# A change to a kernel

A Trainium2 kernel in raw Bass. Each change is traced through the code before it is run; then its result is given, and at the end why.

## The inputs

From the reference program:

~~~python
kernel_name = 'mk_adj_ffn_d1_adj_r2_bff4db'
_drawn_inputs = setup_inputs
def setup_inputs(seed: int=0):
    np.random.seed(seed)
    _w = jnp.asarray
    def _rec_inputs():
        import jax
        import jax.numpy as jnp
        _gk = jax.random.key(seed)
        x = -0.0002928 + 1 * jax.random.normal(jax.random.fold_in(_gk, 1), (64, 128, 128), jnp.float32)
        _w = (1.0 + jnp.arange(128, dtype=jnp.float32)) ** (-0.5)
        _w = _w / _w.mean()
        _pij = jnp.clip(0.03125 * _w[:, None] * _w[None, :], 0.0, 1.0)
        _a = jax.random.uniform(jax.random.fold_in(_gk, 2), (64, 128, 128)) < _pij
        adj = _a.astype(jnp.int32)
        return (x, adj)
    x, adj = _rec_inputs()
    def _L0_gnn_setup():
        import jax, jax.numpy as jnp
        import numpy as np
        ALPHA = 0.2
        NEG_BIG = -9000000000000000.0
        key = jax.random.key(seed)
        k1, k2, k3, k4 = jax.random.split(key, 4)
        B, N, Fin, Fout = (8, 1024, 128, 128)
        h = jax.random.normal(k1, (B, N, Fin), dtype=jnp.float32)
        adj = jax.random.randint(k2, (B, N, N), 0, 2, dtype=jnp.int32)
        gain = 1.414
        limW = gain * np.sqrt(6.0 / (Fin + Fout))
        W = jax.random.uniform(k3, (Fin, Fout), dtype=jnp.float32, minval=-limW, maxval=limW)
        lima = gain * np.sqrt(6.0 / (2 * Fout + 1))
        a = jax.random.uniform(k4, (2 * Fout, 1), dtype=jnp.float32, minval=-lima, maxval=lima)
        return {'h': h, 'adj': adj, 'W': W, 'a': a}
    _L0_gnn_all = _L0_gnn_setup()
    _L0_gnn_in = {k: v for k, v in _L0_gnn_all.items() if k in ('W', 'a')}
    del _L0_gnn_all
    def _L0_ffn_setup():
        import jax, jax.numpy as jnp
        import numpy as np
        D_MODEL = 128
        N_EXPERTS = 16
        HIDDEN = 256
        SCALE = 0.02
        key = jax.random.key(seed)
        ks = jax.random.split(key, 5)
        x = jax.random.normal(ks[0], (4, 4096, D_MODEL), dtype=jnp.float32)
        gate_w = jax.random.normal(ks[1], (D_MODEL, N_EXPERTS), dtype=jnp.float32) * SCALE
        gate_b = jnp.zeros((N_EXPERTS,), dtype=jnp.float32)
        w1 = jax.random.normal(ks[2], (N_EXPERTS, D_MODEL, HIDDEN), dtype=jnp.float32) * SCALE
        w2 = jax.random.normal(ks[3], (N_EXPERTS, D_MODEL, HIDDEN), dtype=jnp.float32) * SCALE
        w3 = jax.random.normal(ks[4], (N_EXPERTS, HIDDEN, D_MODEL), dtype=jnp.float32) * SCALE
        return {'x': x, 'gate_w': gate_w, 'gate_b': gate_b, 'w1': w1, 'w2': w2, 'w3': w3}
    _L0_ffn_all = _L0_ffn_setup()
    _L0_ffn_in = {k: v for k, v in _L0_ffn_all.items() if k in ('gate_w', 'gate_b', 'w1', 'w2', 'w3')}
    del _L0_ffn_all
    return {'x': x, 'adj': adj, 'L0_gnn_W': _L0_gnn_in['W'], 'L0_gnn_a': _L0_gnn_in['a'], 'L0_ffn_gate_w': _L0_ffn_in['gate_w'], 'L0_ffn_gate_b': _L0_ffn_in['gate_b'], 'L0_ffn_w1': _L0_ffn_in['w1'], 'L0_ffn_w2': _L0_ffn_in['w2'], 'L0_ffn_w3': _L0_ffn_in['w3']}
def setup_inputs(seed=0):
    import zlib
    import numpy as np
    out = dict(_drawn_inputs(seed))
    spreads = {'L0_ffn_gate_b': (0.0, 0.8)}
    factors = {'L0_ffn_gate_w': 8.0, 'L0_ffn_w1': 8.0, 'L0_ffn_w2': 8.0, 'L0_ffn_w3': 8.0}
    for name, (base, spread) in spreads.items():
        noise = np.random.default_rng([zlib.crc32(name.encode()), seed]).standard_normal(out[name].shape)
        drawn = base * np.exp(spread * noise) if base else spread * noise
        out[name] = jnp.asarray(drawn.astype(out[name].dtype))
    for name, factor in factors.items():
        out[name] = (out[name] * factor).astype(out[name].dtype)
    return out
~~~

## The kernel

This version passes the check below. Parts that the changes do not touch are left out, as marked.

~~~python
from contextlib import ExitStack
import concourse.bass as bass
from concourse import mybir
F32 = mybir.dt.float32
F32R = mybir.dt.float32r
F16 = mybir.dt.float16
BF16 = mybir.dt.bfloat16
I32 = mybir.dt.int32
U32 = mybir.dt.uint32
ALU = mybir.AluOpType
ACT = mybir.ActivationFunctionType
AX_X = mybir.AxisListType.X
P = 128
EPS = 1e-5
ALPHA = 0.2
NEG_BIG = -9000000000000000.0
def gnn_moe_kernel(nc, x, adj, gnn_w, gnn_a, gate_w, gate_b, w1, w2, w3, out):
    B, N, D = x.shape
    E, _, H = w1.shape
    assert N == P and D == P and H == 2 * P and E == 16
    Q = 4
    GROUPS = B // Q
    TOKENS = B * N
    K = 2
    REGION = TOKENS + P
    assert REGION % P == 0
    NOWHERE = K * TOKENS
    ROW = D + 4
    U = 12
    TILES = -(-(K * TOKENS // P + E - 1) // U) * U
    COUNT_BASE = REGION // P
    rows_dram = nc.dram_tensor("dispatched_rows", [E * REGION + P, ROW], F32).ap()
    result_dram = nc.dram_tensor("expert_results", [K * TOKENS, D], F32).ap()
    ctx = ExitStack()
    with ctx:
        def sb(name, shape, dt):
            return ctx.enter_context(nc.sbuf_tensor(name, shape, dt))
        def sem(name):
            return ctx.enter_context(nc.semaphore(name))
        bank = [ctx.enter_context(nc.psum_tensor(f"bank{i}", [P, 512], F32)) for i in range(8)]
        hT_ps, z_ps, wh_ps, pT_ps, o_ps, h2T_ps, logit_ps, rank_ps = bank
        xT_ps, mlp_ps, gT_ps, y_ps = bank[0:2], bank[2:4], bank[4:6], bank[6:8]
        x_all = sb("x_all", [P, B * D], F32)
        W = 4 * H
        w12_split = sb("w12_split", [P, E * W], F32R)
        w12 = sb("w12", [P, 2, 2 * H], F32)
        w3s = sb("w3s", [P, E * 2 * D], F32)
        ident = sb("ident", [P, P], F32)
        ident_b = sb("ident_b", [P, P], BF16)
        before = sb("before", [P, P], F16)
# ... lines 51 to 54 left out
        eps_col = sb("eps_col", [P, 1], F32)
# ... lines 56 to 62 left out
        wa_rep = sb("wa_rep", [P, 2, P], F32)
        gate_ws = sb("gate_ws", [P, E], F32)
        bias_row = sb("bias_row", [1, Q, E], F32)
        adj_s = sb("adj_s", [P, 2, Q * N], I32)
        mask = sb("mask", [P, 2, Q * N], BF16)
        x_stats = sb("x_stats", [P, Q, 6], F32)
        x2_stats = sb("x2_stats", [P, Q, 6], F32)
        mv = sb("mv", [P, 2 * Q, 2], F32)
        lnv = sb("lnv", [P, 2 * Q], F32)
        rs0 = sb("rs0", [P, 2 * Q], F32)
        rs1 = sb("rs1", [P, 2 * Q], F32)
        rs2 = sb("rs2", [P, 2 * Q], F32)
        rstd = sb("rstd", [P, 2 * Q], F32)
        shift = sb("shift", [P, 2 * Q], F32)
        h = sb("h", [P, Q * D], F32)
        hT = sb("hT", [P, Q * N], F32)
        wh = sb("wh", [P, 2, Q * D], F32)
        relu_z = sb("relu_z", [P, Q * N], F32)
        neg_e = sb("neg_e", [P, Q * N], F32)
        neg_max = sb("neg_max", [P, 2, Q], F32)
        prob = sb("prob", [P, Q * N], F32)
# ... lines 84 to 87 left out
        exp_v = sb("exp_v", [P, Q * D], F32)
        pre = sb("pre", [P, Q * D], F32)
# ... lines 90 to 127 left out
        S = 4
        assert S * K * Q * D == E * 2 * D
        res = w3s[:, :].rearrange("p (s k n) -> p s k n", s=S, k=K)
        X_STARTS = [0, 1, 3]
        X_COUNTS = [1, 2, GROUPS - 3]
# ... lines 133 to 135 left out
        adj_in = [sem(f"adj_in{i}") for i in range(2)]
# ... lines 137 to 151 left out
        w12_hi_done = sem("w12_hi_done")
        w12_lo_done = sem("w12_lo_done")
        mask_done = sem("mask_done")
        stats_done = sem("stats_done")
        rs_done = sem("rs_done")
        h_done = sem("h_done")
        hT_done = sem("hT_done")
        hT_copied = sem("hT_copied")
        z_done = sem("z_done")
        wh_done = sem("wh_done")
        relu_done = sem("relu_done")
        wh_copied = sem("wh_copied")
        e_done = sem("e_done")
        prob_done = sem("prob_done")
        pT_done = sem("pT_done")
        pT_copied = sem("pT_copied")
        o_done = sem("o_done")
        v_done = sem("v_done")
        exp_done = sem("exp_done")
        x2_done = sem("x2_done")
# ... lines 172 to 180 left out
        ln_done = sem("ln_done")
        rs1_done = sem("rs1_done")
        rs2_done = sem("rs2_done")
        r_done = sem("r_done")
        rstd_done = sem("rstd_done")
# ... lines 186 to 188 left out
        pre_done = sem("pre_done")
# ... lines 190 to 218 left out
        def wait(eng, s, value):
            if not isinstance(value, int) or value > 0:
                eng.wait_ge(s, value)
        def wait_apart(eng, *counts):
            counts = [(s, n if isinstance(n, int) else eng.to_reg(n)) for s, n in counts]
            eng.wait_ge(pool_const, 2)
            for s, n in counts:
                wait(eng, s, n)
        def valid(n, end):
            return not isinstance(n, int) or 0 <= n < end
        def iterations(eng, body):
            for it in range(-1, 4):
                body(it, it % 2)
            with eng.Fori(0, (GROUPS - 6) // 2) as trip:
                body(trip * 2 + 4, 0)
                body(trip * 2 + 5, 1)
            for it in range(GROUPS - 2, GROUPS + 3):
                body(it, it % 2)
        def tiles(eng, body):
            body(-1, U - 2)
            body(-1, U - 1)
            for j in range(U):
                body(0, j)
            with eng.Fori(1, TILES // U - 1) as trip:
                for j in range(U):
                    body(trip, j)
            for j in range(U):
                body(TILES // U - 1, j)
            for j in range(2):
                body(TILES // U, j)
        def tile_at(trip, j, ahead):
            trip, j = trip + (j + ahead) // U, (j + ahead) % U
            return trip * U + j, trip, j
        def slot_sent(g, slot):
            return 8 * Q * (g - slot)
        def cols(t, g, n=Q * D):
            return t[:, bass.ds(g * n, n)]
        def fill_up(eng, first, end):
            ends = [eng.alloc_register(f"end{e}") for e in range(first, end)]
            eng.wait_ge(end_done, 1)
            eng.reg_load(ends, end_i[0:1, first:end])
            for reg in ends:
                row = eng.snap(reg, donate=True, min_val=0, max_val=E * REGION - P)
                eng.dma_start(rows_dram[bass.ds(row, P), :], zero_rows[:, :]).then_inc(filled, 16)
        block = ctx.enter_context(nc.Block())
        @block.sync
        def _(sp):
            x_v = x.rearrange("b n f -> n b f")
            adj_v = adj.rearrange("b n m -> n b m")
            def load_x(g):
                sp.dma_start(x_all[:, g * Q * D:(g + 1) * Q * D].rearrange("p (q f) -> p q f", q=Q),
                             x_v[:, g * Q:(g + 1) * Q, :]).then_inc(x_in[sum(g >= n for n in X_STARTS[1:])], 16)
            def load_weights(e, slot):
                wait(sp, w12_lo_done, e - 1)
                for w, column in ((w1, 0), (w2, H)):
                    sp.dma_start(w12[:, slot, column:column + H],
                                 w[bass.ds(e, 1), :, :].rearrange("e d h -> (e d) h")).then_inc(w12_in[slot], 16)
                sp.dma_start(w3s[:, bass.ds(e * (2 * D), 2 * D)].rearrange("p (c d) -> p c d", c=2),
                             w3[bass.ds(e, 1), :, :].rearrange("e (c p) d -> p (e c) d", c=2)).then_inc(w3_in, 16)
            def load_adj(g, slot):
                wait(sp, mask_done, g - 1)
                sp.dma_start(adj_s[:, slot, :].rearrange("p (q m) -> p q m", q=Q),
                             adj_v[:, bass.ds(g * Q, Q), :]).then_inc(adj_in[slot], 16)
            load_x(0)
            sp.dma_start(gw[:, :], gnn_w).then_inc(gnn_in, 16)
            sp.dma_start(a_col[:, :], gnn_a.rearrange("(k f) o -> f (k o)", k=2),
                         allow_slow_non_contiguous=True).then_inc(gnn_in, 16)
            load_adj(0, 0)
            load_x(1)
# ... lines 288 to 308 left out
            def load_rows(trip, j):
                first = sp.value_load(table_r[j:j + 1, bass.ds(trip, 1)], min_val=0, max_val=E * REGION)
                wait(sp, y_out[j], trip * 16)
                sp.dma_start(rows[:, j, :], rows_dram[bass.ds(first, P), :]).then_inc(rows_in[j], 16)
            for j in range(U):
                load_rows(0, j)
# ... lines 315 to 320 left out
            def load_res(g, s):
                wait(sp, sum_done, g - S + 1)
                for k in range(K):
                    sp.dma_start(res[:, s, k, :].rearrange("p (q d) -> p q d", q=Q),
                                 res_v[:, k, bass.ds(g * Q, Q), :]).then_inc(res_in[s], 16)
            for s in range(S):
                load_res(s, s)
# ... lines 328 to 332 left out
        def _(pool):
# ... lines 334 to 346 left out
            nc.gpsimd.iota(count[:, :], [[COUNT_BASE, E]], base=0, channel_multiplier=0,
                           allow_small_or_imprecise_dtypes=True).then_inc(pool_const, 1)
            def scatter(g, slot):
                wait_apart(pool, (pos_done, g + 1),
                           (pay1_done, g + 1))
                for k in range(K):
                    for q in range(Q):
                        nc.gpsimd.indirect_dma_start(
                            out=rows_dram, out_offset=bass.IndirectOffsetOnAxis(
                                ap=pos[:, slot, k, q:q + 1].bitcast(U32), axis=0),
                            in_=pay[:, slot, k, q, :], in_offset=None,
                        ).then_inc(scattered[slot][k], 16)
# ... lines 359 to 361 left out
            def send_y(trip, j):
                wait_apart(pool, (y_copied, trip * U + (j + 1)))
                nc.gpsimd.indirect_dma_start(
                    out=result_dram, out_offset=bass.IndirectOffsetOnAxis(
                        ap=rows[:, j, D:D + 1].bitcast(U32), axis=0),
                    in_=y[:, j, :], in_offset=None, bounds_check=NOWHERE - 1, oob_is_err=False,
                ).then_inc(y_out[j], 16)
# ... lines 369 to 377 left out
        def _(pe):
            pe.wait_ge(pool_const, 2)
            pe.wait_ge(gnn_in, 32)
            nc.tensor.transpose(hT_ps[:, 0:P], gw[:, :], ident[:, :]).then_inc(gwT_done, 1)
            pe.wait_ge(gwT_copied, 1)
            pe.wait_ge(a_spread, 1)
            for k in range(2):
                last = nc.tensor.matmul(z_ps[:, k * P:(k + 1) * P], gwT[:, :], a_rep[:, k, :], start=True, stop=True)
            last.then_inc(wa_done, 1)
            pe.wait_ge(wa_copied, 1)
            def body(it, s):
                g = it - 2
                if valid(g, GROUPS):
                    pe.wait_ge(pT_copied, g + 1)
                    pe.wait_ge(wh_copied, g + 1)
                    wait(pe, v_done, g)
                    for q in range(Q):
                        last = nc.tensor.matmul(o_ps[:, q * D:(q + 1) * D], probT[:, q * N:(q + 1) * N],
                                                wh[:, s, q * D:(q + 1) * D], start=True, stop=True)
                    last.then_inc(o_done, 1)
                g = it
                if valid(g, GROUPS):
                    pe.wait_ge(h_done, g + 1)
                    wait(pe, hT_copied, g)
                    for q in range(Q):
                        last = nc.tensor.transpose(hT_ps[:, q * N:(q + 1) * N], h[:, q * D:(q + 1) * D], ident[:, :])
                    last.then_inc(hT_done, 1)
                g = it - 3
                if valid(g, GROUPS):
                    pe.wait_ge(pay0_done, g + 1)
                    wait(pe, h2T_copied, g)
                    for q in range(Q):
                        last = nc.tensor.transpose(h2T_ps[:, q * N:(q + 1) * N], pay[:, 1 - s, 0, q, 0:D], ident[:, :])
                    last.then_inc(h2T_done, 1)
                g = it - 1
                if valid(g, GROUPS):
                    pe.wait_ge(prob_done, g + 1)
                    wait(pe, pT_copied, g)
                    for q in range(Q):
                        last = nc.tensor.transpose(pT_ps[:, q * N:(q + 1) * N], prob[:, q * N:(q + 1) * N], ident[:, :])
                    last.then_inc(pT_done, 1)
                g = it
                if valid(g, GROUPS):
                    pe.wait_ge(hT_copied, g + 1)
                    wait(pe, e_done, g)
                    nc.tensor.matmul(z_ps[:, :], wa_rep[:, 1, :], hT[:, :], start=True, stop=False,
                                     skip_group_check=True)
                g = it - 3
                if valid(g, GROUPS):
                    if isinstance(g, int) and g == 0:
                        pe.wait_ge(gate_in, 16 * (1 + Q))
                    pe.wait_ge(h2T_copied, g + 1)
                    wait(pe, logit_copied, g)
                    nc.tensor.matmul(logit_ps[:, 0:Q * E], ones_row[:, :], bias_row[:, :, :], start=True, stop=False,
                                     skip_group_check=True)
                    for q in range(Q):
                        last = nc.tensor.matmul(logit_ps[:, q * E:(q + 1) * E], h2T[:, q * N:(q + 1) * N],
                                                gate_ws[:, :], start=False, stop=(q == Q - 1), skip_group_check=True)
                    last.then_inc(logit_done, 1)
                g = it
                if valid(g, GROUPS):
                    pe.wait_ge(mask_done, g + 1)
                    for q in range(Q):
                        nc.tensor.matmul(z_ps[:, q * N:(q + 1) * N], hT[:, q * N:(q + 1) * N], wa_rep[:, 0, :],
                                         start=False, stop=False, skip_group_check=True)
                    nc.tensor.matmul(z_ps[:, :], ident_b[:, :], mask[:, s, :], start=False, stop=True,
                                     skip_group_check=True).then_inc(z_done, 1)
                if valid(g, GROUPS):
                    wait(pe, wh_copied, g)
                    for q in range(Q):
                        last = nc.tensor.matmul(wh_ps[:, q * D:(q + 1) * D], hT[:, q * N:(q + 1) * N], gw[:, :],
                                                start=True, stop=True)
                    last.then_inc(wh_done, 1)
                g = it - 3
                if valid(g, GROUPS):
# ... lines 453 to 465 left out
            pe.wait_ge(pos_done, GROUPS)
            nc.tensor.matmul(rank_ps[:, 0:E], ones_h[:, :], count[:, :], start=True, stop=True).then_inc(total_done, 1)
            pe.wait_ge(tab_done, 1)
            for k in range(2):
                last = nc.tensor.transpose(logit_ps[0:U, k * P:(k + 1) * P], tab3[:, k, :], ident[:, :])
            last.then_inc(tabT_done, 1)
            pe.wait_ge(table_done, 1)
            pe.wait_ge(w12_lo_done, E)
            pe.wait_ge(w3_in, 16 * E)
            expert_reg = [pe.alloc_register(f"expert{j}") for j in range(U)]
            expert = {}
            def load_expert(trip, j):
                pe.reg_load(expert_reg[j], table_e[j:j + 1, bass.ds(trip, 1)])
            def read_expert(j):
                expert[j] = pe.snap(expert_reg[j], min_val=0, max_val=E - 1)
            load_expert(0, 0)
            def tile(trip, j):
                n, tr, m = tile_at(trip, j, 2)
                if valid(n, TILES):
                    pe.wait_ge(rows_in[m], tr * 16 + 16)
                    nc.tensor.transpose(xT_ps[m % 2][:, 0:P], rows[:, m, 0:D], ident[:, :]).then_inc(xT_done, 1)
                n, tr, m = tile_at(trip, j, -2)
                if valid(n, TILES):
# ... lines 489 to 518 left out
        def _(act):
            nc.scalar.preload_act_table_set("natural_log_exp_and_others")
            act.wait_ge(gwT_done, 1)
            nc.scalar.activation(gwT[:, :], hT_ps[:, 0:P], ACT.Copy).then_inc(gwT_copied, 1)
            act.wait_ge(wa_done, 1)
            nc.scalar.activation(wa_rep[:, :, :], z_ps[:, 0:2 * P], ACT.Copy).then_inc(wa_copied, 1)
            def body(it, s):
                g = it - 1
                if valid(g, GROUPS):
                    act.wait_ge(e_done, g + 1)
                    wait(act, pT_done, g)
                    for q in range(Q):
                        last = nc.scalar.activation(prob[:, q * N:(q + 1) * N], neg_e[:, q * N:(q + 1) * N], ACT.Exp,
                                                    bias=neg_max[:, 1 - s, q:q + 1], scale=-1.0,
                                                    accum_out=row_sum[:, 1 - s, q:q + 1])
                    last.then_inc(prob_done, 1)
                g = it - 2
                if valid(g, GROUPS):
                    act.wait_ge(v_done, g + 1)
                    wait(act, x2_done, g)
                    nc.scalar.activation(exp_v[:, :], v1m[:, :], ACT.Exp, bias=ones_e[:, 0:1]).then_inc(exp_done, 1)
                g = it
                if valid(g, GROUPS):
                    act.wait_ge(hT_done, g + 1)
                    wait(act, wh_done, g)
                    nc.scalar.activation(hT[:, :], hT_ps[:, :], ACT.Copy).then_inc(hT_copied, 1)
                g = it - 3
                if valid(g, GROUPS):
                    act.wait_ge(h2T_done, g + 1)
                    wait(act, logit_done, g)
                    nc.scalar.activation(h2T[:, :], h2T_ps[:, :], ACT.Copy).then_inc(h2T_copied, 1)
                g = it - 1
                if valid(g, GROUPS):
                    act.wait_ge(pT_done, g + 1)
                    wait(act, o_done, g)
                    nc.scalar.activation(probT[:, :], pT_ps[:, :], ACT.Copy).then_inc(pT_copied, 1)
                e = it - 1
                if valid(e, E):
                    wait_apart(act, (w12_in[1 - s], (e - (1 - s)) * 16 + 32))
                    nc.scalar.activation(w12_split[:, bass.ds(e * W, 2 * H)], w12[:, 1 - s, :], ACT.Copy).then_inc(w12_hi_done, 1)
                if valid(it + 1, GROUPS) or valid(it - 2, GROUPS):
                    act.wait_ge(stats_done, it + 2)
                    nc.scalar.activation(lnv[:, :], mv[:, :, 1], ACT.Ln, bias=eps_col[:, 0:1]).then_inc(ln_done, 1)
                    act.wait_ge(ln_done, it + 2)
                    nc.scalar.activation(rs0[:, :], lnv[:, :], ACT.Exp, scale=-0.5).then_inc(rs_done, 1)
                g = it
                if valid(g, GROUPS):
                    act.wait_ge(z_done, g + 1)
                    wait(act, e_done, g)
                    nc.scalar.activation(relu_z[:, :], z_ps[:, :], ACT.Relu, scale=1 / ALPHA - 1).then_inc(relu_done, 1)
                g = it + 1
                if valid(g, GROUPS):
                    wait_apart(act, (rstd_done, g + 1),
                               (hT_done, g))
                    for q in range(Q):
                        last = nc.scalar.activation(h[:, q * D:(q + 1) * D], x_all[:, bass.ds(g * (Q * D) + q * D, D)],
                                                    ACT.Identity, bias=shift[:, Q + q:Q + q + 1],
                                                    scale=rstd[:, Q + q:Q + q + 1])
                    last.then_inc(h_done, 1)
                g = it - 2
                if valid(g, GROUPS):
                    counts = [(rstd_done, g + 4)]
                    if not isinstance(g, int) or g >= 2:
                        counts += [(scattered[s][0], slot_sent(g, s))]
                    wait_apart(act, *counts)
                    for q in range(Q):
                        last = nc.scalar.activation(pay[:, s, 0, q, 0:D], x_all[:, bass.ds(g * (Q * D) + q * D, D)],
                                                    ACT.Identity, bias=shift[:, q:q + 1], scale=rstd[:, q:q + 1])
                    last.then_inc(pay0_done, 1)
                g = it
                if valid(g, GROUPS):
                    act.wait_ge(wh_done, g + 1)
                    wait(act, o_done, g - 1)
                    nc.scalar.activation(wh[:, s, :], wh_ps[:, :], ACT.Copy, bias=-1.0).then_inc(wh_copied, 1)
            iterations(act, body)
            act.wait_ge(gap_done, GROUPS)
            nc.scalar.activation(exp_gap[:, :], gap[:, :], ACT.Exp).then_inc(gap_exp, 1)
            fill_up(act, E // 2, E)
            nc.scalar.preload_act_table_set("silu_and_others")
            def tile(trip, j):
# ... lines 599 to 604 left out
                if valid(n, TILES):
                    act.wait_ge(xT_done, n + 1)
                    wait(act, mlp_done, n - 1)
                    nc.scalar.activation(xT_hi[:, m % 2, :], xT_ps[m % 2][:, 0:P], ACT.Copy).then_inc(xT_hi_done, 1)
                n, tr, m = tile_at(trip, j, -2)
                if valid(n, TILES):
                    act.wait_ge(y_done, n + 1)
                    wait(act, y_out[m], tr * 16)
                    nc.scalar.activation(y[:, m, :], y_ps[m % 2][:, 0:D], ACT.Copy).then_inc(y_copied, 1)
            tiles(act, tile)
            out_v = out.rearrange("b n f -> n b f")
# ... lines 616 to 620 left out
        def _(dve):
# ... lines 622 to 629 left out
            nc.vector.tensor_copy(ident_b[:, :], ident[:, :])
            nc.vector.tensor_scalar(region_no[:, :], expert_no[:, :], float(REGION), None, ALU.mult)
            dve.wait_ge(gnn_in, 32)
            for k in range(2):
                last = nc.vector.tensor_copy(a_rep[:, k, :], a_col[:, k:k + 1].to_broadcast([P, P]))
            last.then_inc(a_spread, 1)
            def body(it, s):
                newton = valid(it + 1, GROUPS) or valid(it - 2, GROUPS)
                g = it - 3
                if valid(g, GROUPS):
                    counts = [(pay0_done, g + 1)]
                    if not isinstance(g, int) or g >= 2:
                        counts += [(scattered[1 - s][1], slot_sent(g, 1 - s))]
                    wait_apart(dve, *counts)
                    nc.vector.tensor_copy(pay[:, 1 - s, 1, :, 0:D], pay[:, 1 - s, 0, :, 0:D])
                    nc.vector.tensor_copy(pay[:, 1 - s, :, :, D].bitcast(I32), dest_all[:, :, bass.ds(g * Q, Q)])\
                        .then_inc(pay1_done, 1)
                n = it + 1
                if valid(n, GROUPS):
                    for part, start in enumerate(X_STARTS):
                        if isinstance(n, int) and n == start:
                            dve.wait_ge(x_in[part], 16 * X_COUNTS[part])
                    wait_apart(dve, (stats_done, n))
                    for q in range(Q):
                        last = nc.vector.bn_stats(x_stats[:, q, :], x_all[:, bass.ds(n * (Q * D) + q * D, D)])
                    last.then_inc(x_stats_done, 1)
                g = it - 2
                if valid(g, GROUPS):
                    xg = cols(x_all, g)
                    dve.wait_ge(prob_done, g + 1)
                    nc.vector.reciprocal(inv_sum[:, :], row_sum[:, s, :]).then_inc(inv_done, 1)
                    dve.wait_ge(o_done, g + 1)
                    dve.wait_ge(inv_done, g + 1)
                    wait(dve, exp_done, g)
                    nc.vector.tensor_tensor(v1m[:, :].rearrange("p (q d) -> p q d", q=Q),
                                            o_ps[:, :].rearrange("p (q d) -> p q d", q=Q),
                                            inv_sum[:, :].unsqueeze(2).to_broadcast([P, Q, D]),
                                            ALU.mult).then_inc(v_done, 1)
                    dve.wait_ge(v_done, g + 1)
                    nc.vector.scalar_tensor_tensor(pre[:, :], v1m[:, :], -1.0, xg, ALU.max, ALU.add).then_inc(pre_done, 1)
                e = it - 1
                if valid(e, E):
                    wait_apart(dve, (w12_hi_done, e + 1))
                    nc.vector.tensor_tensor(w12_split[:, bass.ds(e * W + 2 * H, 2 * H)], w12[:, 1 - s, :],
                                            w12_split[:, bass.ds(e * W, 2 * H)].bitcast(F32),
                                            ALU.subtract).then_inc(w12_lo_done, 1)
                g = it - 2
                if valid(g, GROUPS):
                    dve.wait_ge(exp_done, g + 1)
                    dve.wait_ge(pre_done, g + 1)
                    nc.vector.scalar_tensor_tensor(xg, exp_v[:, :], 1.0, pre[:, :], ALU.min, ALU.add)\
                        .then_inc(x2_done, 1)
                n = it + 1
                if valid(n, GROUPS):
                    dve.wait_ge(adj_in[1 - s], (n - (1 - s)) * 8 + 16)
                    wait(dve, z_done, n - 1)
                    nc.vector.tensor_scalar(mask[:, 1 - s, :], adj_s[:, 1 - s, :], 0, NEG_BIG, ALU.is_le, ALU.mult)\
                        .then_inc(mask_done, 1)
                g = it - 2
                if valid(g, GROUPS):
                    wait_apart(dve, (x2_done, g + 1))
                    for q in range(Q):
                        last = nc.vector.bn_stats(x2_stats[:, q, :], x_all[:, bass.ds(g * (Q * D) + q * D, D)])
                    last.then_inc(x2_stats_done, 1)
                if valid(n, GROUPS):
                    wait_apart(dve, (x_stats_done, n + 1),
                               (rstd_done, n))
                    for q in range(Q):
                        last = nc.vector.bn_aggr(mv[:, Q + q, :], x_stats[:, q, :])
                    if not valid(g, GROUPS):
                        last.then_inc(stats_done, 1)
                if valid(g, GROUPS):
                    wait_apart(dve, (x2_stats_done, g + 1),
                               (rstd_done, it + 1))
                    for q in range(Q):
                        last = nc.vector.bn_aggr(mv[:, q, :], x2_stats[:, q, :])
                    last.then_inc(stats_done, 1)
                g = it - 3
                if valid(g, GROUPS):
# ... lines 709 to 716 left out
                        last = nc.vector.max_index(top_i[:, q, :], top[:, q, :], logits[:, q, :])
                    last.then_inc(top_i_done, 1)
                if newton:
                    dve.wait_ge(rs_done, it + 2)
                    nc.vector.scalar_tensor_tensor(rs1[:, :], mv[:, :, 1], EPS, rs0[:, :], ALU.add, ALU.mult)\
                        .then_inc(rs1_done, 1)
                if valid(g, GROUPS):
                    dve.wait_ge(top_i_done, g + 1)
# ... lines 725 to 727 left out
                        top_i[:, :, 0:K].rearrange("p q k -> p k q").unsqueeze(3).to_broadcast([P, K, Q, E]),
                        ALU.is_equal).then_inc(each_chosen, 1)
                if newton:
                    dve.wait_ge(rs1_done, it + 2)
                    nc.vector.scalar_tensor_tensor(rs2[:, :], rs1[:, :], -0.5, rs0[:, :], ALU.mult, ALU.mult)\
                        .then_inc(rs2_done, 1)
                if valid(g, GROUPS):
                    nc.vector.tensor_tensor(gap[:, bass.ds(g * Q, Q)], top[:, :, 1], top[:, :, 0], ALU.subtract)\
                        .then_inc(gap_done, 1)
                if newton:
                    dve.wait_ge(rs2_done, it + 2)
                    wait(dve, pay0_done, it - 2)
                    if valid(it, GROUPS):
                        wait(dve, h_done, it + 1)
                    nc.vector.scalar_tensor_tensor(rstd[:, :], rs2[:, :], 1.5, rs0[:, :], ALU.add, ALU.mult)\
                        .then_inc(r_done, 1)
                if valid(g, GROUPS):
                    dve.wait_ge(each_chosen, g + 1)
                    wait(dve, rank_done, g)
                    nc.vector.tensor_tensor(chosen_h[:, :, :], chosen[:, 0, :, :], chosen[:, 1, :, :], ALU.add)\
                        .then_inc(chosen_done, 1)
                if newton:
                    dve.wait_ge(r_done, it + 2)
                    nc.vector.scalar_tensor_tensor(shift[:, :], mv[:, :, 0], -1.0, rstd[:, :], ALU.mult, ALU.mult)\
                        .then_inc(rstd_done, 1)
                if valid(g, GROUPS):
                    dve.wait_ge(chosen_done, g + 1)
# ... lines 755 to 757 left out
                if valid(g, GROUPS):
                    wait_apart(dve, (relu_done, g + 1),
                               (prob_done, g))
                    for q in range(Q):
                        last = nc.vector.tensor_tensor_reduce(
                            neg_e[:, q * N:(q + 1) * N], z_ps[:, q * N:(q + 1) * N], relu_z[:, q * N:(q + 1) * N],
                            -ALPHA, 3.0e38, ALU.add, ALU.min, neg_max[:, s, q:q + 1])
                    last.then_inc(e_done, 1)
                g = it - 3
                if valid(g, GROUPS):
                    dve.wait_ge(rank_done, g + 1)
                    nc.vector.tensor_tensor(
                        rank_of[:, :, :, :],
                        rank_ps[:, 0:Q * E].rearrange("p (q e) -> p q e", q=Q).unsqueeze(1).to_broadcast([P, K, Q, E]),
                        chosen[:, :, :, :], ALU.mult).then_inc(rank_of_done, 1)
                    dve.wait_ge(group_n_done, g + 1)
                    nc.vector.tensor_tensor(count[:, :], count[:, :], group_n[:, :], ALU.add).then_inc(count_done, 1)
# ... lines 775 to 781 left out
            nc.vector.scalar_tensor_tensor(cnt_i[:, :], rank_ps[:, 0:E], float(P - 1), region_no[:, :],
                                           ALU.add, ALU.subtract).then_inc(tab_step, 1)
            dve.wait_ge(tab_step, 1)
            nc.vector.tensor_scalar(ntile_i[:, :], cnt_i[:, :], 7, None, ALU.arith_shift_right).then_inc(tab_step, 1)
# ... lines 786 to 814 left out
            dve.wait_ge(gate_step, 2)
            nc.vector.tensor_tensor(gate[:, 1, :], exp_gap[:, :], gate[:, 0, :], ALU.mult).then_inc(gate_step, 1)
            def tile(trip, j):
                n, tr, m = tile_at(trip, j, 0)
# ... lines 819 to 829 left out
                if valid(n, TILES):
                    dve.wait_ge(xT_hi_done, n + 1)
                    nc.vector.tensor_tensor(xT_lo[:, m % 2, :], xT_ps[m % 2][:, 0:P], xT_hi[:, m % 2, :].bitcast(F32),
                                            ALU.subtract).then_inc(xT_lo_done, 1)
            tiles(dve, tile)
            dve.wait_ge(gate_step, 3)
            def gate_results(trip, s):
                g = trip * S + s
                dve.wait_ge(res_in[s], trip * 32 + 32)
                r = res[:, s, :, :].rearrange("p k (q d) -> p k q d", q=Q)
                nc.vector.tensor_tensor(r, r, gate[:, :, bass.ds(g * Q, Q)].unsqueeze(3).to_broadcast([P, K, Q, D]),
                                        ALU.mult).then_inc(gated_done, 1)
            def add_results(g, s):
                dve.wait_ge(both_done, g + 1)
                nc.vector.tensor_tensor(cols(x_all, g), cols(x_all, g), res[:, s, 0, :], ALU.add).then_inc(sum_done, 1)
# ... lines 845 to 853 left out
_INS = ["x", "adj", "L0_gnn_W", "L0_gnn_a", "L0_ffn_gate_w", "L0_ffn_gate_b", "L0_ffn_w1", "L0_ffn_w2", "L0_ffn_w3"]
def kernel(**inputs):
# ... lines 856 to 860 left out
    for name in _INS:
        a = np.ascontiguousarray(inputs[name])
        arrays[f"in_{name}"] = a
        args.append(nc.dram_tensor(f"in_{name}", a.shape, mybir.dt.from_np(a.dtype), kind="ExternalInput").ap())
    x = arrays["in_x"]
    args.append(nc.dram_tensor("out", x.shape, mybir.dt.from_np(x.dtype), kind="ExternalOutput").ap())
# ... lines 867 to 870 left out
~~~

## The check

Each version is built for the chip and then run in the instruction-level simulator with its race detector on. The run must end, and the outputs must be finite and agree with the reference within bounds. A version can fail by a data race, a semaphore race, a deadlock, NaN or inf, wrong values, a read of memory that it has not written, or a refusal by the build. The simulator fills memory that was never written with NaN and refuses most reads of bytes that still belong to an earlier tile.

## Change 1, to the kernel above

~~~diff
--- before.py
+++ after.py
@@ -227,7 +227,7 @@
         def valid(n, end):
             return not isinstance(n, int) or 0 <= n < end
         def iterations(eng, body):
-            for it in range(-1, 4):
+            for it in range(-2, 4):
                 body(it, it % 2)
             with eng.Fori(0, (GROUPS - 6) // 2) as trip:
                 body(trip * 2 + 4, 0)
@@ -386,6 +386,13 @@
             last.then_inc(wa_done, 1)
             pe.wait_ge(wa_copied, 1)
             def body(it, s):
+                g = it
+                if valid(g, GROUPS):
+                    pe.wait_ge(h_done, g + 1)
+                    wait(pe, hT_copied, g)
+                    for q in range(Q):
+                        last = nc.tensor.transpose(hT_ps[:, q * N:(q + 1) * N], h[:, q * D:(q + 1) * D], ident[:, :])
+                    last.then_inc(hT_done, 1)
                 g = it - 2
                 if valid(g, GROUPS):
                     pe.wait_ge(pT_copied, g + 1)
@@ -395,13 +402,6 @@
                         last = nc.tensor.matmul(o_ps[:, q * D:(q + 1) * D], probT[:, q * N:(q + 1) * N],
                                                 wh[:, s, q * D:(q + 1) * D], start=True, stop=True)
                     last.then_inc(o_done, 1)
-                g = it
-                if valid(g, GROUPS):
-                    pe.wait_ge(h_done, g + 1)
-                    wait(pe, hT_copied, g)
-                    for q in range(Q):
-                        last = nc.tensor.transpose(hT_ps[:, q * N:(q + 1) * N], h[:, q * D:(q + 1) * D], ident[:, :])
-                    last.then_inc(hT_done, 1)
                 g = it - 3
                 if valid(g, GROUPS):
                     pe.wait_ge(pay0_done, g + 1)
@@ -409,19 +409,27 @@
                     for q in range(Q):
                         last = nc.tensor.transpose(h2T_ps[:, q * N:(q + 1) * N], pay[:, 1 - s, 0, q, 0:D], ident[:, :])
                     last.then_inc(h2T_done, 1)
-                g = it - 1
-                if valid(g, GROUPS):
-                    pe.wait_ge(prob_done, g + 1)
-                    wait(pe, pT_copied, g)
-                    for q in range(Q):
-                        last = nc.tensor.transpose(pT_ps[:, q * N:(q + 1) * N], prob[:, q * N:(q + 1) * N], ident[:, :])
-                    last.then_inc(pT_done, 1)
                 g = it
                 if valid(g, GROUPS):
                     pe.wait_ge(hT_copied, g + 1)
                     wait(pe, e_done, g)
                     nc.tensor.matmul(z_ps[:, :], wa_rep[:, 1, :], hT[:, :], start=True, stop=False,
                                      skip_group_check=True)
+                g = it - 1
+                if valid(g, GROUPS):
+                    pe.wait_ge(prob_done, g + 1)
+                    wait(pe, pT_copied, g)
+                    for q in range(Q):
+                        last = nc.tensor.transpose(pT_ps[:, q * N:(q + 1) * N], prob[:, q * N:(q + 1) * N], ident[:, :])
+                    last.then_inc(pT_done, 1)
+                g = it
+                if valid(g, GROUPS):
+                    pe.wait_ge(mask_done, g + 1)
+                    for q in range(Q):
+                        nc.tensor.matmul(z_ps[:, q * N:(q + 1) * N], hT[:, q * N:(q + 1) * N], wa_rep[:, 0, :],
+                                         start=False, stop=False, skip_group_check=True)
+                    nc.tensor.matmul(z_ps[:, :], ident_b[:, :], mask[:, s, :], start=False, stop=True,
+                                     skip_group_check=True).then_inc(z_done, 1)
                 g = it - 3
                 if valid(g, GROUPS):
                     if isinstance(g, int) and g == 0:
@@ -435,13 +443,6 @@
                                                 gate_ws[:, :], start=False, stop=(q == Q - 1), skip_group_check=True)
                     last.then_inc(logit_done, 1)
                 g = it
-                if valid(g, GROUPS):
-                    pe.wait_ge(mask_done, g + 1)
-                    for q in range(Q):
-                        nc.tensor.matmul(z_ps[:, q * N:(q + 1) * N], hT[:, q * N:(q + 1) * N], wa_rep[:, 0, :],
-                                         start=False, stop=False, skip_group_check=True)
-                    nc.tensor.matmul(z_ps[:, :], ident_b[:, :], mask[:, s, :], start=False, stop=True,
-                                     skip_group_check=True).then_inc(z_done, 1)
                 if valid(g, GROUPS):
                     wait(pe, wh_copied, g)
                     for q in range(Q):
@@ -523,6 +524,11 @@
             act.wait_ge(wa_done, 1)
             nc.scalar.activation(wa_rep[:, :, :], z_ps[:, 0:2 * P], ACT.Copy).then_inc(wa_copied, 1)
             def body(it, s):
+                g = it
+                if valid(g, GROUPS):
+                    act.wait_ge(hT_done, g + 1)
+                    wait(act, wh_done, g)
+                    nc.scalar.activation(hT[:, :], hT_ps[:, :], ACT.Copy).then_inc(hT_copied, 1)
                 g = it - 1
                 if valid(g, GROUPS):
                     act.wait_ge(e_done, g + 1)
@@ -537,47 +543,47 @@
                     act.wait_ge(v_done, g + 1)
                     wait(act, x2_done, g)
                     nc.scalar.activation(exp_v[:, :], v1m[:, :], ACT.Exp, bias=ones_e[:, 0:1]).then_inc(exp_done, 1)
-                g = it
-                if valid(g, GROUPS):
-                    act.wait_ge(hT_done, g + 1)
-                    wait(act, wh_done, g)
-                    nc.scalar.activation(hT[:, :], hT_ps[:, :], ACT.Copy).then_inc(hT_copied, 1)
                 g = it - 3
                 if valid(g, GROUPS):
                     act.wait_ge(h2T_done, g + 1)
                     wait(act, logit_done, g)
                     nc.scalar.activation(h2T[:, :], h2T_ps[:, :], ACT.Copy).then_inc(h2T_copied, 1)
+                g = it + 1
+                if valid(g, GROUPS):
+                    wait_apart(act, (rstd_done, g + 1),
+                               (hT_done, g))
+                    for q in range(Q):
+                        last = nc.scalar.activation(h[:, q * D:(q + 1) * D], x_all[:, bass.ds(g * (Q * D) + q * D, D)],
+                                                    ACT.Identity, bias=shift[:, Q + q:Q + q + 1],
+                                                    scale=rstd[:, Q + q:Q + q + 1])
+                    last.then_inc(h_done, 1)
                 g = it - 1
                 if valid(g, GROUPS):
                     act.wait_ge(pT_done, g + 1)
                     wait(act, o_done, g)
                     nc.scalar.activation(probT[:, :], pT_ps[:, :], ACT.Copy).then_inc(pT_copied, 1)
+                if valid(it + 2, GROUPS) or valid(it - 2, GROUPS):
+                    act.wait_ge(stats_done, it + 3)
+                    nc.scalar.activation(lnv[:, :], mv[:, :, 1], ACT.Ln, bias=eps_col[:, 0:1]).then_inc(ln_done, 1)
+                    act.wait_ge(ln_done, it + 3)
+                    nc.scalar.activation(rs0[:, :], lnv[:, :], ACT.Exp, scale=-0.5).then_inc(rs_done, 1)
+                g = it
+                if valid(g, GROUPS):
+                    act.wait_ge(z_done, g + 1)
+                    wait(act, e_done, g)
+                    nc.scalar.activation(relu_z[:, :], z_ps[:, :], ACT.Relu, scale=1 / ALPHA - 1).then_inc(relu_done, 1)
                 e = it - 1
                 if valid(e, E):
                     wait_apart(act, (w12_in[1 - s], (e - (1 - s)) * 16 + 32))
                     nc.scalar.activation(w12_split[:, bass.ds(e * W, 2 * H)], w12[:, 1 - s, :], ACT.Copy).then_inc(w12_hi_done, 1)
-                if valid(it + 1, GROUPS) or valid(it - 2, GROUPS):
-                    act.wait_ge(stats_done, it + 2)
-                    nc.scalar.activation(lnv[:, :], mv[:, :, 1], ACT.Ln, bias=eps_col[:, 0:1]).then_inc(ln_done, 1)
-                    act.wait_ge(ln_done, it + 2)
-                    nc.scalar.activation(rs0[:, :], lnv[:, :], ACT.Exp, scale=-0.5).then_inc(rs_done, 1)
                 g = it
                 if valid(g, GROUPS):
-                    act.wait_ge(z_done, g + 1)
-                    wait(act, e_done, g)
-                    nc.scalar.activation(relu_z[:, :], z_ps[:, :], ACT.Relu, scale=1 / ALPHA - 1).then_inc(relu_done, 1)
-                g = it + 1
-                if valid(g, GROUPS):
-                    wait_apart(act, (rstd_done, g + 1),
-                               (hT_done, g))
-                    for q in range(Q):
-                        last = nc.scalar.activation(h[:, q * D:(q + 1) * D], x_all[:, bass.ds(g * (Q * D) + q * D, D)],
-                                                    ACT.Identity, bias=shift[:, Q + q:Q + q + 1],
-                                                    scale=rstd[:, Q + q:Q + q + 1])
-                    last.then_inc(h_done, 1)
+                    act.wait_ge(wh_done, g + 1)
+                    wait(act, o_done, g - 1)
+                    nc.scalar.activation(wh[:, s, :], wh_ps[:, :], ACT.Copy, bias=-1.0).then_inc(wh_copied, 1)
                 g = it - 2
                 if valid(g, GROUPS):
-                    counts = [(rstd_done, g + 4)]
+                    counts = [(rstd_done, g + 5)]
                     if not isinstance(g, int) or g >= 2:
                         counts += [(scattered[s][0], slot_sent(g, s))]
                     wait_apart(act, *counts)
@@ -585,11 +591,6 @@
                         last = nc.scalar.activation(pay[:, s, 0, q, 0:D], x_all[:, bass.ds(g * (Q * D) + q * D, D)],
                                                     ACT.Identity, bias=shift[:, q:q + 1], scale=rstd[:, q:q + 1])
                     last.then_inc(pay0_done, 1)
-                g = it
-                if valid(g, GROUPS):
-                    act.wait_ge(wh_done, g + 1)
-                    wait(act, o_done, g - 1)
-                    nc.scalar.activation(wh[:, s, :], wh_ps[:, :], ACT.Copy, bias=-1.0).then_inc(wh_copied, 1)
             iterations(act, body)
             act.wait_ge(gap_done, GROUPS)
             nc.scalar.activation(exp_gap[:, :], gap[:, :], ACT.Exp).then_inc(gap_exp, 1)
@@ -634,7 +635,7 @@
                 last = nc.vector.tensor_copy(a_rep[:, k, :], a_col[:, k:k + 1].to_broadcast([P, P]))
             last.then_inc(a_spread, 1)
             def body(it, s):
-                newton = valid(it + 1, GROUPS) or valid(it - 2, GROUPS)
+                newton = valid(it + 2, GROUPS) or valid(it - 2, GROUPS)
                 g = it - 3
                 if valid(g, GROUPS):
                     counts = [(pay0_done, g + 1)]
@@ -644,7 +645,7 @@
                     nc.vector.tensor_copy(pay[:, 1 - s, 1, :, 0:D], pay[:, 1 - s, 0, :, 0:D])
                     nc.vector.tensor_copy(pay[:, 1 - s, :, :, D].bitcast(I32), dest_all[:, :, bass.ds(g * Q, Q)])\
                         .then_inc(pay1_done, 1)
-                n = it + 1
+                n = it + 2
                 if valid(n, GROUPS):
                     for part, start in enumerate(X_STARTS):
                         if isinstance(n, int) and n == start:
@@ -667,19 +668,6 @@
                                             ALU.mult).then_inc(v_done, 1)
                     dve.wait_ge(v_done, g + 1)
                     nc.vector.scalar_tensor_tensor(pre[:, :], v1m[:, :], -1.0, xg, ALU.max, ALU.add).then_inc(pre_done, 1)
-                e = it - 1
-                if valid(e, E):
-                    wait_apart(dve, (w12_hi_done, e + 1))
-                    nc.vector.tensor_tensor(w12_split[:, bass.ds(e * W + 2 * H, 2 * H)], w12[:, 1 - s, :],
-                                            w12_split[:, bass.ds(e * W, 2 * H)].bitcast(F32),
-                                            ALU.subtract).then_inc(w12_lo_done, 1)
-                g = it - 2
-                if valid(g, GROUPS):
-                    dve.wait_ge(exp_done, g + 1)
-                    dve.wait_ge(pre_done, g + 1)
-                    nc.vector.scalar_tensor_tensor(xg, exp_v[:, :], 1.0, pre[:, :], ALU.min, ALU.add)\
-                        .then_inc(x2_done, 1)
-                n = it + 1
                 if valid(n, GROUPS):
                     dve.wait_ge(adj_in[1 - s], (n - (1 - s)) * 8 + 16)
                     wait(dve, z_done, n - 1)
@@ -687,6 +675,11 @@
                         .then_inc(mask_done, 1)
                 g = it - 2
                 if valid(g, GROUPS):
+                    dve.wait_ge(exp_done, g + 1)
+                    dve.wait_ge(pre_done, g + 1)
+                    nc.vector.scalar_tensor_tensor(xg, exp_v[:, :], 1.0, pre[:, :], ALU.min, ALU.add)\
+                        .then_inc(x2_done, 1)
+                if valid(g, GROUPS):
                     wait_apart(dve, (x2_done, g + 1))
                     for q in range(Q):
                         last = nc.vector.bn_stats(x2_stats[:, q, :], x_all[:, bass.ds(g * (Q * D) + q * D, D)])
@@ -700,7 +693,7 @@
                         last.then_inc(stats_done, 1)
                 if valid(g, GROUPS):
                     wait_apart(dve, (x2_stats_done, g + 1),
-                               (rstd_done, it + 1))
+                               (rstd_done, it + 2))
                     for q in range(Q):
                         last = nc.vector.bn_aggr(mv[:, q, :], x2_stats[:, q, :])
                     last.then_inc(stats_done, 1)
@@ -717,7 +710,7 @@
                         last = nc.vector.max_index(top_i[:, q, :], top[:, q, :], logits[:, q, :])
                     last.then_inc(top_i_done, 1)
                 if newton:
-                    dve.wait_ge(rs_done, it + 2)
+                    dve.wait_ge(rs_done, it + 3)
                     nc.vector.scalar_tensor_tensor(rs1[:, :], mv[:, :, 1], EPS, rs0[:, :], ALU.add, ALU.mult)\
                         .then_inc(rs1_done, 1)
                 if valid(g, GROUPS):
@@ -728,17 +721,17 @@
                         top_i[:, :, 0:K].rearrange("p q k -> p k q").unsqueeze(3).to_broadcast([P, K, Q, E]),
                         ALU.is_equal).then_inc(each_chosen, 1)
                 if newton:
-                    dve.wait_ge(rs1_done, it + 2)
+                    dve.wait_ge(rs1_done, it + 3)
                     nc.vector.scalar_tensor_tensor(rs2[:, :], rs1[:, :], -0.5, rs0[:, :], ALU.mult, ALU.mult)\
                         .then_inc(rs2_done, 1)
                 if valid(g, GROUPS):
                     nc.vector.tensor_tensor(gap[:, bass.ds(g * Q, Q)], top[:, :, 1], top[:, :, 0], ALU.subtract)\
                         .then_inc(gap_done, 1)
                 if newton:
-                    dve.wait_ge(rs2_done, it + 2)
+                    dve.wait_ge(rs2_done, it + 3)
                     wait(dve, pay0_done, it - 2)
-                    if valid(it, GROUPS):
-                        wait(dve, h_done, it + 1)
+                    if valid(it + 1, GROUPS):
+                        wait(dve, h_done, it + 2)
                     nc.vector.scalar_tensor_tensor(rstd[:, :], rs2[:, :], 1.5, rs0[:, :], ALU.add, ALU.mult)\
                         .then_inc(r_done, 1)
                 if valid(g, GROUPS):
@@ -747,7 +740,7 @@
                     nc.vector.tensor_tensor(chosen_h[:, :, :], chosen[:, 0, :, :], chosen[:, 1, :, :], ALU.add)\
                         .then_inc(chosen_done, 1)
                 if newton:
-                    dve.wait_ge(r_done, it + 2)
+                    dve.wait_ge(r_done, it + 3)
                     nc.vector.scalar_tensor_tensor(shift[:, :], mv[:, :, 0], -1.0, rstd[:, :], ALU.mult, ALU.mult)\
                         .then_inc(rstd_done, 1)
                 if valid(g, GROUPS):
@@ -763,6 +756,12 @@
                             neg_e[:, q * N:(q + 1) * N], z_ps[:, q * N:(q + 1) * N], relu_z[:, q * N:(q + 1) * N],
                             -ALPHA, 3.0e38, ALU.add, ALU.min, neg_max[:, s, q:q + 1])
                     last.then_inc(e_done, 1)
+                e = it - 1
+                if valid(e, E):
+                    wait_apart(dve, (w12_hi_done, e + 1))
+                    nc.vector.tensor_tensor(w12_split[:, bass.ds(e * W + 2 * H, 2 * H)], w12[:, 1 - s, :],
+                                            w12_split[:, bass.ds(e * W, 2 * H)].bitcast(F32),
+                                            ALU.subtract).then_inc(w12_lo_done, 1)
                 g = it - 3
                 if valid(g, GROUPS):
                     dve.wait_ge(rank_done, g + 1)
~~~

### Trace

1. Hunks in diff order.
 - `iterations` starts at -2 instead of -1, for every engine that uses it.
 - PE: the hT transposes (bank `hT_ps`) move first. The first z matmul moves ahead of the pT transposes, and the z finish moves ahead of the logits.
 - ACT: the hT copy goes first. `h` moves before the probT copy. Ln/Exp is gated on `it + 2` with counts `it + 3`. relu precedes the w12 copy, the wh copy precedes `pay`, and pay's count becomes `g + 5`.
 - DVE: `newton` and the x_stats block use `it + 2`. The w12_lo block moves behind e_done. The line `n = it + 1` before the mask block is deleted, and the mask moves ahead of the x2 step. The Newton counts become `it + 3`, and the h wait becomes `valid(it + 1)` with `it + 2`.

2. Sizes: B = 64 and Q = 4, so GROUPS = 16. Trips are -2..3, then the Fori with 5 trips covers 4..13, then 14..18. Python gives -2 % 2 = 0, so s = 0 at it = -2 and s = 1 at it = -1. In the Fori, `valid` is always true. The farthest look-ahead is 13 + 2 = 15, a real group, so this closes.

3. Do the Newton counts still match? stats_done rises once per trip from -2, so it is it + 3 after trip it. At -2 and -1, `not valid(g, GROUPS)` makes the x part increment. From it = 2 the x2 part does it, and at 14..17 the x2 part alone. The waits `stats_done, it + 3`, `rs_done, it + 3`, `rs1_done`, `rs2_done` and `r_done` agree. `h` of group g is made at ACT trip g - 1, and its rstd at DVE trip g - 2, which leaves rstd_done = g + 1, as waited. pay at it = g + 2 needs g + 5 = it + 3, which also matches.

4. Can rstd be overwritten too early? At DVE trip it, `wait(dve, h_done, it + 2)` covers h of group it + 1, the previous Newton result. ACT issues that `h` before its Ln of the same trip. `pay0_done, it - 2` covers the earlier pay. Closed.

5. Do the PE and ACT moves make a cycle? PE z(it) starts after `e_done, g`, from DVE trip it - 1. The pT transposes need prob_done = it, which needs e_done = it. z(it) finishes without relu(it), and ACT relu follows the probT copy, whose input pT(it - 1) PE issues before the z finish. w12_hi now follows relu, and w12_lo follows e_done on DVE, so that order agrees. No cycle appears here.

6. The mask block: which n does it see? The last assignment is now `n = it + 2`, and the block still has `adj_in[1 - s], (n - (1 - s)) * 8 + 16`, `mask[:, 1 - s, :]` and `adj_s[:, 1 - s, :]`. With n = it + 1, 1 - s was the parity of n. With n = it + 2 the parity of n is s. Does anything else flip the slot? PE reads `mask[:, s, :]` at g = it, which is slot g % 2, and `load_adj` is called as `load_adj(0, 0)`. Nothing flips it, so each mask goes to the other slot.

7. First trips by hand. At it = -2, n = 0 and s = 0. DVE waits adj_in[1] >= (0 - 1) * 8 + 16 = 8, reads adj_s slot 1 (group 1's data, assuming the hidden call follows the same parity) and writes mask slot 1; mask_done = 1. The value 8 is half of a DMA's 16. The Trainium skill's DMA page says that only the full 16 means the data landed, so this wait does not cover the whole slot.

8. At it = -1, n = 1 and s = 1. DVE waits adj_in[0] >= (1 - 0) * 8 + 16 = 24, then writes mask slot 0; mask_done = 2. Group 0 gives only 16, so 24 needs group 2's load to be part done. That load waits only for `mask_done, g - 1` = 1, which came from reading slot 1. Nothing has waited for adj_in[0] = 16. So load 2 can overwrite adj_s slot 0 while load 0 is still in flight, and two DMAs count on one semaphore.

9. PE at it = 0 waits `mask_done, g + 1` = 1 and reads mask slot 0. That count was given by the write to slot 1. The write to slot 0 is DVE's at it = -1, with mask_done = 2. Does another PE wait imply it? h_done >= 1 comes from ACT's h(0), which needs rstd_done >= 1, made at DVE trip -2. hT_copied follows from h. None reaches trip -1's mask write. The PE read and the DVE write of mask slot 0 are unordered. If PE is early, it reads bytes never written.

10. Middle trip: it = 4, n = 6, s = 0. The wait is adj_in[1] >= 5 * 8 + 16 = 56. Loads 1, 3 and 5 make 48 and load 7 makes 64, so the wait again falls inside a load. DVE rewrites mask slot 1 after z_done >= 5, while PE's z(5) is to read slot 1. If that wait passes, the wrong group's mask can be used.

11. Last n: it = 13, n = 15, s = 1. The wait is adj_in[0] >= 15 * 8 + 16 = 136. The even groups 0..14 give 8 * 16 = 128, and no group 16 exists. If nothing stops the run before, DVE waits here for ever.

12. Lines 288 to 308 (SP order of loads), 622 to 629 and parts of the bodies are left out; none is needed for the pairs in steps 8 and 9.

13. Forecast: the slot parity of the mask block is broken by the look-ahead of two. First met are the unordered accesses at start-up: load 2 against load 0 in adj_s slot 0, and PE's read against DVE's write in mask slot 0. These lack an order on every schedule, so the race detector should stop the run with a data race. The half-count waits on adj_in could instead be named a semaphore race. An unwritten mask read is a possible form of the same fault.

Verdict before the run: it fails with a data race (chance of passing: 2 in 100).

### Result

The version failed with a semaphore race.

~~~text
SemaphoreRace: DVE (I-3934) waits for semaphore $106 adj_in1 >= 8, which can be met part-way through SP (I-57) (incremented it to 16): on hardware the wait may pass before all of it has landed.
~~~

## Trying a fix

Step 7 found it, from step 6's parity: DVE's I-3934 is the mask block's wait at it = -2, asking adj_in1 for (0 - 1) * 8 + 16 = 8, while SP's I-57 raises adj_in1 to 16. Restoring n = it + 1 for that block alone mends every slot.

~~~diff
--- before.py
+++ after.py
@@ -669,4 +669,5 @@
                     dve.wait_ge(v_done, g + 1)
                     nc.vector.scalar_tensor_tensor(pre[:, :], v1m[:, :], -1.0, xg, ALU.max, ALU.add).then_inc(pre_done, 1)
+                n = it + 1
                 if valid(n, GROUPS):
                     dve.wait_ge(adj_in[1 - s], (n - (1 - s)) * 8 + 16)
@@ -685,4 +686,5 @@
                         last = nc.vector.bn_stats(x2_stats[:, q, :], x_all[:, bass.ds(g * (Q * D) + q * D, D)])
                     last.then_inc(x2_stats_done, 1)
+                n = it + 2
                 if valid(n, GROUPS):
                     wait_apart(dve, (x_stats_done, n + 1),
~~~

With n = it + 1 the slot 1 - s is n's parity, every adj_in wait is a multiple of 16, and z_done >= n - 1 protects the mask slot. The second assignment keeps bn_aggr two groups ahead. The risk is a deadlock: x_stats now runs ahead of the mask, and w12_lo behind it, while the left-out SP order of loads is unknown. The printed counts close, so passing is likely. Chance of passing: 80 in 100.

The patched version passed the check.

The run confirms that the two assignments cure the fault and that the feared deadlock does not occur in the simulator, though the patched version was not run on a chip. The x statistics keep their look-ahead of two. The mask gives up its extra trip of look-ahead but keeps its earlier place ahead of the x2 step. The two assignments were tested only together.

## Why change 1 failed

The deciding rule is on the Trainium skill's DMA page: only the full 16 shows that a load has landed. Before the change, `n = it + 1` matched slot `1 - s`, so each wait counted whole loads.

A chip would be harmed too: a mask could take bytes not yet landed or mix two groups' adjacency, and the `adj_in` waits would end in a hang (not run).

The trace in hindsight. Step 7 had the reported wait exactly. Step 13 went wrong in placing "load 2 against load 0" and the mask read first and so forecasting a data race, with the semaphore race as its second choice. The first mask wait precedes both, and it is wrong on every schedule.

Step 9 is false in "None reaches trip -1's mask write". PE's z(0) needs `hT_copied` 1. ACT issues that copy after trip -1's `act.wait_ge(stats_done, it + 3)`, which is 2, and DVE issues the `bn_aggr` giving 2 after trip -1's mask on its FIFO queue. So that read very likely follows the write. With it fall step 13's claim that the two accesses of mask slot 0 lack an order on every schedule, and its unwritten mask read.

Step 6 is right that the slot is no longer n's parity, but the slot written at trip it is still the one that PE reads at it + 1; the wait and the count are what is shifted. Step 10's rewrite of mask slot 1 would very likely precede z(5) in the same way, and 56 could be met only with load 7 already landing in adj_s slot 1.

Step 3 leaves out trips 0 and 1, where the x part also increments `stats_done`; its counts hold. Step 8's early reload and step 11's count stand by the printed lines (not run); the patched version has neither. Step 12 is too sure for step 8's pair, since the left-out SP lines hold the place where load 2 is issued and whatever SP waits for before it.

To carry over. When a look-ahead is changed, or the assignment of a loop index is moved or dropped, recompute every DMA wait that uses the index, together with its slot. Where each load adds 16, a wait for a value that is no multiple of 16 can be met part-way through a load, and a multiple of 16 must still count the right load of that slot.
